# A change to a kernel

A Trainium2 kernel in Tile for eight cores. Each change is traced through the code before it is run; then its result is given, and at the end why.

## The inputs

From the reference program:

~~~python
kernel_name = 'mk_seq_preln_d2_jaxref_r8_064b3a'
~~~

The reference program's inputs, by name, type and shape, before any split over the cores:

~~~text
L0_attn_x: bfloat16 [32, 256, 128]
L0_attn_W_qkv: bfloat16 [16, 128, 24]
L0_attn_b_qkv: bfloat16 [16, 24]
L0_attn_W_proj: bfloat16 [128, 128]
L0_attn_b_proj: bfloat16 [128]
L0_ffn_Wg: bfloat16 [8, 128, 128]
L0_ffn_Wu: bfloat16 [8, 128, 128]
L0_ffn_Wd: bfloat16 [8, 128, 128]
L0_ffn_Wr: bfloat16 [128, 8]
L0_ffn_temperature: bfloat16 [1]
L1_attn_Wq: bfloat16 [128, 128]
L1_attn_Wk: bfloat16 [128, 128]
L1_attn_Wv: bfloat16 [128, 128]
L1_attn_Wo: bfloat16 [128, 128]
L1_attn_alibi_slopes: bfloat16 [16]
L1_attn_power: bfloat16 [1]
L1_ffn_w_gate: bfloat16 [352, 128]
L1_ffn_w_up: bfloat16 [352, 128]
L1_ffn_w_down: bfloat16 [128, 352]
~~~

## The kernel

This version passes the check below. Lines that stand in the diff are not repeated here, as marked.

~~~python
import math
import numpy as np
import concourse.bass as bass
import concourse.tile as tile
from concourse import mybir
dt = mybir.dt
# ... lines 7 to 17 stand in the diff
    c[:, C_ID:C_ID + 128] = np.eye(128)
    for j in range(4):
        c[:, C_MK + j] = ((p // 8) % 4 == j)
    c[:, C_U:C_U + 128] = (p[:, None] > np.arange(128)[None, :])
    c[:, C_Q:C_Q + 256] = np.arange(256)[None, :]
    for g in range(4):
# ... lines 24 to 29 stand in the diff
    for e in range(8):
        c[e, e, :] = 1.0
        c[e + 8, e, :] = 1.0
    return c.reshape(16, 1024)
def _iota_table():
    c = np.zeros((128, 32), np.float32)
    c[:, :] = np.tile(8.0 - np.arange(8), 4)[None, :]
    return c
GC = 1.0 / math.e
GL = 0.5 - math.log(4.0 / 3.0)
GU = 0.5
MS = 2.0 ** -10
LS = math.exp(-4.0)
PS = 2.0 ** 15
def kernel(tc, ins, outs):
    nc = tc.nc
    with nc.allow_low_precision(reason="fp16/bf16 operands chosen per stage"):
        _body(tc, nc, ins, outs)
def _body(tc, nc, ins, outs):
    import contextlib
    es = contextlib.ExitStack()
    with es:
        cst = es.enter_context(tc.sbuf_pool(name="cst", bufs=1))
        wk = es.enter_context(tc.sbuf_pool(name="wk", bufs=2))
        wo = es.enter_context(tc.sbuf_pool(name="wo", bufs=1))
        sm = es.enter_context(tc.sbuf_pool(name="sm", bufs=2))
        psS = es.enter_context(tc.psum_pool(name="psS", bufs=2))
        psM = es.enter_context(tc.psum_pool(name="psM", bufs=4))
        def S_tile():
            return psS.tile([128, 1024], F32, name="S")
        def M_tile(d=F32):
# ... lines 61 to 75 stand in the diff
                pass
            nc.gpsimd.dma_start(bqk[:, 0:1], ins["L0_attn_b_qkv"][:, 8:16].unsqueeze(2))
            nc.gpsimd.dma_start(bqk[:, 1:2], ins["L0_attn_b_qkv"][:, 0:8].unsqueeze(2))
        brow = cst.tile([1, 256], BF, name="brow")
        nc.gpsimd.dma_start(brow[:, 0:128].rearrange("o (h e) -> o h e", h=16), ins["L0_attn_b_qkv"][:, 16:24].unsqueeze(0))
        nc.gpsimd.dma_start(brow[:, 128:256], ins["L0_attn_b_proj"][:].unsqueeze(0))
        wg = cst.tile([128, 8, 128], BF, name="wg")
        wu = cst.tile([128, 8, 128], BF, name="wu")
        wdb = cst.tile([128, 8, 128], BF, name="wdb")
        nc.sync.dma_start(wg[:], ins["L0_ffn_Wg"].rearrange("e d i -> d e i"))
# ... lines 86 to 92 stand in the diff
        slb = cst.tile([16, 1], BF, name="slb")
# ... lines 94 to 100 stand in the diff
        for i, n in enumerate(("gate", "up")):
            for r in range(3):
                rows = min(128, 352 - 128 * r)
                nc.sync.dma_start(w4b[0:rows, i * 384 + r * 128:i * 384 + r * 128 + 128], ins["L1_ffn_w_" + n][128 * r:128 * r + rows, :])
# ... lines 105 to 114 stand in the diff
        nc.gpsimd.tensor_copy(identb[:], ident)
        id2k = cst.tile([128, 128], F16, name="id2k")
        nc.gpsimd.tensor_scalar(id2k[:], ident, 2.0 / MS, 0.0, O.mult, O.add)
        epsc = cst.tile([128, 4], F32, name="epsc")
        nc.vector.memset(epsc[:, 0:1], 1e-5)
        nc.vector.memset(epsc[:, 1:2], LS)
        nc.vector.memset(epsc[:, 2:3], 0.5 * LS)
        nc.vector.memset(epsc[:, 3:4], 15.0 * math.log(2.0))
        eps_ln, b_y, b_z, b_p = (epsc[:, i:i + 1] for i in range(4))
        sc32 = cst.tile([128, 4], F32, name="sc32")
        nc.vector.tensor_copy(sc32[:, 0:2], scal[:])
# ... lines 126 to 165 stand in the diff
            ps = M_tile()
# ... lines 167 to 186 stand in the diff
                nc.scalar.activation(qt[:], qp[:], A.Identity, bias=qbias)
# ... lines 188 to 293 stand in the diff
            nc.scalar.activation(hi[:], ps[:], A.Copy)
            nc.vector.tensor_tensor(lo[:], ps[:], hi[:], O.subtract)
            lg = M_tile()
# ... lines 297 to 302 stand in the diff
            def s1(n):
                return sm.tile([128, 4], F32, name=n)
            def bc(a):
                return a[:].unsqueeze(2).broadcast_to([128, 4, 8])
            inh = s8("inh")
            nc.scalar.activation(inh[:], lg[:, 0:32].rearrange("p (t e) -> p t e", t=4), A.Exp, scale=ninvT)
            V.tensor_scalar(inh[:], inh[:], 1.0, None, O.add)
            V.reciprocal(inh[:], inh[:])
            zone = s8("zone")
            V.tensor_scalar(zone[:], inh[:], GL, None, O.is_ge)
            V.scalar_tensor_tensor(zone[:], inh[:], GU, zone[:], O.is_le, O.mult)
            dist = s8("dist")
            V.tensor_scalar(dist[:], inh[:], GC, None, O.subtract)
            V.scalar_tensor_tensor(dist[:], dist[:], -1.0, dist[:], O.mult, O.max)
            w = s8("w")
            nc.scalar.activation(w[:], dist[:], A.Exp, scale=-10.0)
            fb = s8("fb")
            nc.scalar.activation(fb[:], dist[:], A.Exp, scale=-1.0 / 0.3)
            V.tensor_tensor(w[:], w[:], zone[:], O.mult)
            ws = s1("ws")
            V.tensor_reduce(ws[:], w[:], AX, O.add)
            no = s1("no")
            V.tensor_scalar(no[:], ws[:], 1e-8, None, O.is_lt)
            mx, key, msk, m2, cur = s1("mx"), s8("key"), s8("msk"), s8("m2"), s8("cur")
            src = fb
            for rnd in range(2):
                V.tensor_reduce(mx[:], src[:], AX, O.max)
                V.tensor_tensor(key[:], src[:], bc(mx), O.is_equal)
                V.tensor_tensor(key[:], key[:], io32[:], O.mult)
                V.tensor_reduce(mx[:], key[:], AX, O.max)
                V.tensor_tensor(m2[:], key[:], bc(mx), O.is_equal)
                if rnd == 0:
                    V.tensor_copy(msk[:], m2[:])
                    V.scalar_tensor_tensor(cur[:], m2[:], -4.0, fb[:], O.mult, O.add)
                    src = cur
                else:
                    V.tensor_tensor(msk[:], msk[:], m2[:], O.add)
            V.tensor_tensor(fb[:], fb[:], msk[:], O.mult)
            V.tensor_tensor(fb[:], fb[:], bc(no), O.mult)
            V.tensor_scalar(no[:], no[:], -1.0, 1.0, O.mult, O.add)
            V.tensor_tensor(w[:], w[:], bc(no), O.mult)
            V.tensor_tensor(w[:], w[:], fb[:], O.add)
            V.tensor_reduce(ws[:], w[:], AX, O.add)
            V.tensor_scalar(ws[:], ws[:], 1e-8, None, O.max)
            V.reciprocal(ws[:], ws[:])
            w16 = sm.tile([128, 4, 2, 8], F32, name="w16")
            whb = sm.tile([128, 4, 8], BF, name="whb")
            V.tensor_tensor(w[:], w[:], bc(ws), O.mult)
            V.tensor_copy(whb[:], w[:])
            V.tensor_copy(w16[:, :, 0, :], whb[:])
            V.tensor_tensor(w16[:, :, 1, :], w[:], whb[:], O.subtract)
            wps = M_tile()
            for t in range(4):
# ... lines 356 to 385 stand in the diff
            sc = pool.tile([128, nb], F32, name="sc" + tg)
            nc.vector.tensor_scalar(sc[:], am[:], 1.0 / 6.0, 1e-12, O.mult, O.max)
            rs = pool.tile([128, nb], F32, name="rs" + tg)
# ... lines 389 to 440 stand in the diff
            nsl = pr.tile([16, 1], F32, name="nsl")
            nc.vector.tensor_copy(sl32[:], slb[:])
            nc.vector.tensor_scalar(nsl[:], sl32[:], -1.0, None, O.mult)
            f = pr.tile([16, 256], F32, name="f")
            hl = pr.tile([16, 3, 256], BF, name="hl")
            nc.gpsimd.tensor_scalar(f[:], c32[0:16, C_Q:C_Q + 256], sl32[:], 0.0, O.mult, O.add)
            nc.gpsimd.tensor_copy(hl[:, 0], f[:])
            nc.gpsimd.tensor_tensor(hl[:, 1], f[:], hl[:, 0], O.subtract)
            nc.gpsimd.tensor_scalar(hl[:, 2], c32[0:16, C_Q:C_Q + 256], 0.0, nsl[:], O.mult, O.add)
            for g in range(4):
                for r in range(3):
                    nc.gpsimd.dma_start(qaug[32 * g + r:32 * g + r + 1], hl[4 * g:4 * g + 4, r, :])
            ucm = cst.tile([128, 256], F16, name="ucm")
            cc = pr.tile([128, 1], F32, name="cc")
            lf = pr.tile([128, 1], F32, name="lf")
            nc.vector.memset(lf[:], math.log(0.5) - math.log(10001.0))
            nc.scalar.activation(cc[:], lf[:], A.Exp, scale=power, bias=b_p)
# ... lines 458 to 466 stand in the diff
                for c in range(3):
                    nn = min(128, 352 - 128 * c)
                    nc.tensor.transpose(ps[:, 128 * c:128 * c + nn], qwf[0:nn, 384 * i + 128 * c:384 * i + 128 * c + 128], ident[0:nn, 0:nn])
                nc.vector.tensor_copy(wgT[:, i, :], ps[:, 0:352])
            ps = M_tile()
            for c in range(3):
                nn = min(128, 352 - 128 * c)
# ... lines 474 to 489 stand in the diff
~~~

## The check

Each version is built for the chip and then run in the instruction-level simulator with its race detector on. The run must end, and the outputs must be finite and agree with the reference within bounds. A version can fail by a data race, a semaphore race, a deadlock, NaN or inf, wrong values, a read of memory that it has not written, or a refusal by the build. The simulator fills memory that was never written with NaN and refuses most reads of bytes that still belong to an earlier tile. Tile gives a tile its slot at its first write; tiles of one tag take their slots in the order in which the code first writes them, while other ready work may be reordered; a deadlock over slots is found when the kernel is built.

## Change 1, to the kernel above

~~~diff
--- before.py
+++ after.py
@@ -7,11 +7,11 @@
 A = mybir.ActivationFunctionType
 O = mybir.AluOpType
 AX = mybir.AxisListType.X
-F32, F16, BF = dt.float32, dt.float16, dt.bfloat16
+F32, F16, BF, FR = dt.float32, dt.float16, dt.bfloat16, dt.float32r
 def input_shard_spec():
     return {"L0_attn_x": (("core_a", "core_b", "hbm"), None, None)}
-C_ID, C_MK, C_U, C_Q, C_KR = 0, 128, 132, 260, 516
-C_N = 644
+C_ID, C_MK, C_U, C_Q, C_KR, C_KD = 0, 128, 132, 260, 516, 644
+C_N = 772
 def _const_table():
     c = np.zeros((128, C_N), np.float32)
     p = np.arange(128)
@@ -24,6 +24,8 @@
         c[32 * g, C_KR:C_KR + 128] = 1.0
         c[32 * g + 1, C_KR:C_KR + 128] = 1.0
         c[32 * g + 2, C_KR:C_KR + 128] = np.arange(128)
+        c[32 * g:32 * g + 2, C_KD:C_KD + 128] = 1.0
+        c[32 * g + 2, C_KD:C_KD + 128] = np.arange(128) % 64
     return c
 def _onehot_table():
     c = np.zeros((16, 8, 128), np.float32)
@@ -61,15 +63,17 @@
             if d == F32:
                 return psM.tile([128, 512], F32, name="M", tag="M")
             return psM.tile([128, 1024], d, name="Mb", tag="M")
+        es.enter_context(tc.manual_schedule(engines={mybir.EngineType.Activation}))
+        nc.scalar.preload_act_table_set("natural_log_exp_and_others")
         x = cst.tile([128, 8, 128], BF, name="x")
         nc.sync.dma_start(x[:], ins["L0_attn_x"].rearrange("b (t p) d -> p (b t) d", p=128))
         ctab = nc.inline_tensor(_const_table(), name="ctab")
         c32 = cst.tile([128, C_N], F32, name="c32")
-        nc.scalar.dma_start(c32[:], ctab[:])
+        nc.sync.dma_start(c32[:], ctab[:])
         wqkv = cst.tile([128, 16, 24], BF, name="wqkv")
         nc.sync.dma_start(wqkv[:], ins["L0_attn_W_qkv"].rearrange("h d e -> d h e"))
         wp0b = cst.tile([128, 128], BF, name="wp0b")
-        nc.scalar.dma_start(wp0b[:], ins["L0_attn_W_proj"][:, :])
+        nc.sync.dma_start(wp0b[:], ins["L0_attn_W_proj"][:, :])
         bqk = cst.tile([128, 2], BF, name="bqk")
         with nc.allow_non_contiguous_dma(reason="small bias"):
             for h in range(16):
@@ -86,7 +90,7 @@
         nc.sync.dma_start(wu[:], ins["L0_ffn_Wu"].rearrange("e d i -> d e i"))
         nc.sync.dma_start(wdb[:], ins["L0_ffn_Wd"].rearrange("e i d -> i e d"))
         wr = cst.tile([128, 8], BF, name="wr")
-        nc.scalar.dma_start(wr[:], ins["L0_ffn_Wr"][:, :])
+        nc.sync.dma_start(wr[:], ins["L0_ffn_Wr"][:, :])
         scal = cst.tile([128, 2], BF, name="scal")
         nc.gpsimd.dma_start(scal[:, 0:1], ins["L0_ffn_temperature"][:].unsqueeze(0).broadcast_to([128, 1]))
         nc.gpsimd.dma_start(scal[:, 1:2], ins["L1_attn_power"][:].unsqueeze(0).broadcast_to([128, 1]))
@@ -94,7 +98,7 @@
         nc.gpsimd.dma_start(slb[:], ins["L1_attn_alibi_slopes"][:].unsqueeze(1))
         w1b = cst.tile([128, 4, 128], BF, name="w1b")
         for i, n in enumerate(("Wq", "Wk", "Wv", "Wo")):
-            nc.scalar.dma_start(w1b[:, i, :], ins["L1_attn_" + n][:, :])
+            nc.sync.dma_start(w1b[:, i, :], ins["L1_attn_" + n][:, :])
         w4b = cst.tile([128, 1120], BF, name="w4b")
         nc.gpsimd.memset(w4b[:, 256:384], 0.0)
         nc.gpsimd.memset(w4b[:, 640:768], 0.0)
@@ -105,10 +109,10 @@
         nc.sync.dma_start(w4b[:, 768:1120], ins["L1_ffn_w_down"][:, :])
         oh32 = cst.tile([16, 1024], F32, name="oh32")
         otab = nc.inline_tensor(_onehot_table(), name="otab")
-        nc.scalar.dma_start(oh32[:], otab[:])
+        nc.sync.dma_start(oh32[:], otab[:])
         itab = nc.inline_tensor(_iota_table(), name="itab")
         io32 = cst.tile([128, 4, 8], F32, name="io32")
-        nc.scalar.dma_start(io32[:].rearrange("p a b -> p (a b)"), itab[:])
+        nc.sync.dma_start(io32[:].rearrange("p a b -> p (a b)"), itab[:])
         ident = c32[:, C_ID:C_ID + 128]
         mk = c32[:, C_MK:C_MK + 4]
         identb = cst.tile([128, 128], BF, name="identb")
@@ -126,40 +130,43 @@
         nc.vector.reciprocal(sc32[:, 2:3], sc32[:, 0:1])
         nc.vector.tensor_scalar(sc32[:, 2:3], sc32[:, 2:3], -1.0, None, O.mult)
         ninvT, power = sc32[:, 2:3], sc32[:, 1:2]
-        wq0 = cst.tile([128, 128], F32, name="wq0")
-        wk0 = cst.tile([128, 128], F32, name="wk0")
-        wv0 = cst.tile([128, 128], F32, name="wv0")
+        wq0 = cst.tile([128, 128], FR, name="wq0")
+        wk0 = cst.tile([128, 128], FR, name="wk0")
+        wv0 = cst.tile([128, 128], FR, name="wv0")
         for w, o in ((wk0, 0), (wq0, 8), (wv0, 16)):
             nc.vector.tensor_copy(w[:].rearrange("p (h e) -> p h e", h=16), wqkv[:, :, o:o + 8])
-        wp0 = cst.tile([128, 128], F32, name="wp0")
+        wp0 = cst.tile([128, 128], FR, name="wp0")
         nc.gpsimd.tensor_copy(wp0[:], wp0b[:])
         bqk32 = cst.tile([128, 2], F32, name="bqk32")
         nc.vector.tensor_copy(bqk32[:], bqk[:])
-        ones = cst.tile([1, 128], F32, name="ones")
-        nc.vector.memset(ones[:], 1.0)
-        brow32 = cst.tile([1, 256], F32, name="brow32")
+        ones = cst.tile([1, 128], FR, name="ones")
+        nc.vector.tensor_scalar(ones[:], c32[0:1, 0:128], 0.0, 1.0, O.mult, O.add)
+        brow32 = cst.tile([1, 256], FR, name="brow32")
         nc.vector.tensor_copy(brow32[:], brow[:])
-        wd = cst.tile([128, 8, 128], F32, name="wd")
+        wd = cst.tile([128, 8, 128], FR, name="wd")
         nc.gpsimd.tensor_copy(wd[:], wdb[:])
         oh = cst.tile([16, 8, 128], BF, name="oh")
         nc.gpsimd.tensor_copy(oh[:].rearrange("p a b -> p (a b)"), oh32[:])
         kaug = cst.tile([128, 128], BF, name="kaug")
         nc.gpsimd.tensor_copy(kaug[:], c32[:, C_KR:C_KR + 128])
+        kaugd = cst.tile([128, 128], BF, name="kaugd")
+        nc.gpsimd.tensor_copy(kaugd[:], c32[:, C_KD:C_KD + 128])
         Vx = [cst.tile([128, 8, 16, 9], F16, name=f"Vx{i}") for i in range(2)]
-        for v in Vx:
+        Vm = [cst.tile([128, 4, 16, 9], F16, name=f"Vm{i}") for i in range(2)]
+        for v in Vx + Vm:
             nc.gpsimd.memset(v[:, :, :, 8:9], 1.0)
-        def layernorm(src, hf):
-            st = sm.tile([128, 4, 6], F32, name="st")
-            mv = sm.tile([128, 4, 2], F32, name="mv")
-            for t in range(4):
+        def layernorm(src, n):
+            st = sm.tile([128, n, 6], F32, name=f"st{n}")
+            mv = sm.tile([128, n, 2], F32, name=f"mv{n}")
+            for t in range(n):
                 nc.vector.bn_stats(st[:, t, :], src(t))
                 nc.vector.bn_aggr(mv[:, t, :], st[:, t, :])
-            r = sm.tile([128, 4, 2], F32, name="r")
+            r = sm.tile([128, n, 2], F32, name=f"r{n}")
             nc.scalar.activation(r[:, :, 0], mv[:, :, 1], A.Ln, bias=eps_ln)
             nc.scalar.activation(r[:, :, 0], r[:, :, 0], A.Exp, scale=-0.5)
             nc.vector.scalar_tensor_tensor(r[:, :, 1], mv[:, :, 0], -1.0, r[:, :, 0], O.mult, O.mult)
-            xn = wk.tile([128, 4, 128], F32, name="xn")
-            for t in range(4):
+            xn = wk.tile([128, n, 128], F32, name=f"xn{n}")
+            for t in range(n):
                 nc.gpsimd.tensor_scalar(xn[:, t, :], src(t), r[:, t, 0:1], r[:, t, 1:2], O.mult, O.add)
             return xn
         def transpose4(xn):
@@ -167,20 +174,16 @@
             for t in range(4):
                 nc.tensor.transpose(ps[:, 128 * t:128 * t + 128], xn[:, t, :], ident)
             return ps
-        def qkv(hf, xn, wq, wk_, wv, qscale, qbias, kbias, vx, vbias):
+        def qkv(hf, xn, wq, wk_, wv, qscale, qbias, kbias, vx, vm, vbias):
             ps = transpose4(xn)
-            xT = wk.tile([128, 512], F32, name="xT")
+            xT = wk.tile([128, 512], FR, name="xT")
             nc.vector.tensor_copy(xT[:], ps[:])
+            xTm = wk.tile([128, 2, 2, 64], FR, name="xTm")
+            nc.gpsimd.tensor_copy(xTm[:], xT[:].rearrange("p (b k c) -> p b k c", b=2, k=4)[:, :, 0::2, :])
             qp = M_tile()
             nc.tensor.matmul(qp[:], wq, xT[:], start=True, stop=True)
             kp = M_tile()
             nc.tensor.matmul(kp[:], wk_, xT[:], start=True, stop=True)
-            vp = M_tile()
-            for t in range(4):
-                o = vp[:, 128 * t:128 * t + 128]
-                nc.tensor.matmul(o, xT[:, 128 * t:128 * t + 128], wv, start=True, stop=vbias is None)
-                if vbias is not None:
-                    nc.tensor.matmul(o, ones[:], vbias, start=False, stop=True)
             qt = wk.tile([128, 512], F16, name="qt")
             kt = wk.tile([128, 512], F16, name="kt")
             if qbias is not None:
@@ -188,106 +191,158 @@
                 nc.scalar.activation(kt[:], kp[:], A.Identity, bias=kbias)
             else:
                 nc.scalar.activation(qt[:], qp[:], A.Copy, scale=qscale)
-                nc.scalar.activation(kt[:], kp[:], A.Copy)
-            nc.vector.tensor_copy(vx[:, 4 * hf:4 * hf + 4, :, 0:8], vp[:].rearrange("p (t h e) -> p t h e", t=4, h=16))
+                nc.vector.tensor_copy(kt[:], kp[:])
             qm = wk.tile([128, 4, 512], F16, name="qm")
             for j in range(4):
                 nc.vector.tensor_scalar(qm[:, j, :], qt[:], mk[:, j:j + 1], None, O.mult)
+            vp = M_tile()
+            for t in range(4):
+                o = vp[:, 128 * t:128 * t + 128]
+                nc.tensor.matmul(o, xT[:, 128 * t:128 * t + 128], wv, start=True, stop=vbias is None)
+                if vbias is not None:
+                    nc.tensor.matmul(o, ones[:], vbias, start=False, stop=True)
+            nc.vector.tensor_copy(vx[:, 4 * hf:4 * hf + 4, :, 0:8], vp[:].rearrange("p (t h e) -> p t h e", t=4, h=16))
+            vp = M_tile()
+            for b in range(2):
+                o = vp[:, 128 * b:128 * b + 128]
+                nc.tensor.matmul(o, xTm[:, b].rearrange("p k c -> p (k c)"), wv, start=True, stop=vbias is None)
+                if vbias is not None:
+                    nc.tensor.matmul(o, ones[:], vbias, start=False, stop=True)
+            nc.vector.tensor_copy(vm[:, 2 * hf:2 * hf + 2, :, 0:8], vp[:, 0:256].rearrange("p (t h e) -> p t h e", t=2, h=16))
             return qm, kt
-        def scores(ps, gi, g, j0, nj, kt, qm, k0, q0, nq, aug):
-            o = ps[:, 512 * gi:512 * gi + 512]
-            nc.tensor.matmul(o, kt[32 * g:32 * g + 32, k0:k0 + 128], qm[32 * g:32 * g + 32, j0:j0 + nj, q0:q0 + nq],
-                             start=True, stop=aug is None, tile_position=(32 * g, 0))
-            if aug is not None:
-                nc.tensor.matmul(o, kaug[32 * g:32 * g + 3, :], aug[32 * g:32 * g + 3, j0:j0 + nj, 0:nq],
-                                 start=False, stop=True, tile_position=(32 * g, 0))
-        def attention(hf, b, qm, kt, vx, layer):
+        def attention(hf, b, qm, kt, vx, vm, layer):
             T0 = b * 256
-            P0 = wk.tile([128, 4, 4, 256], F16, name="P0")
-            P1 = wk.tile([128, 4, 4, 128], F16, name="P1")
-            aug = qaug if layer else None
-            for gp in range(2):
-                for sub in range(3):
+            PA = wk.tile([128, 16, 128], F16, name="PA")
+            PB = wk.tile([128, 4, 2, 4, 64], F16, name="PB")
+            PD = wk.tile([128, 4, 4, 64], F16, name="PD")
+            MM = nc.tensor.matmul
+            pend = []
+            def K(g, k0, m):
+                return kt[32 * g:32 * g + 32, T0 + k0:T0 + k0 + m]
+            def Q(g, q0, n):
+                return qm[32 * g:32 * g + 32, :, T0 + q0:T0 + q0 + n]
+            def bias(o, g, lhs, q0, n):
+                if layer:
+                    MM(o, lhs[32 * g:32 * g + 3, :], qaug[32 * g:32 * g + 3, :, q0:q0 + n], start=False, stop=True,
+                       tile_position=(32 * g, 0), skip_group_check=True)
+            def finish(z, n, dst, kind, gp):
+                if layer:
+                    nc.scalar.activation(dst, z[:, 0:n], A.Exp, bias=b_p, scale=power)
+                if kind == 1:
+                    dd = PB[:, 2 * gp:2 * gp + 2].rearrange("p g y j q -> p (g y j) q")
+                    nc.gpsimd.affine_select(dd, dd, pattern=[[0, 16], [1, 64]], compare_op=O.is_ge, fill=0.0, base=64, channel_multiplier=-1)
+                elif kind == 2:
+                    for hh in range(2):
+                        dd = PD[64 * hh:64 * hh + 64, 2 * gp:2 * gp + 2].rearrange("p g j q -> p (g j) q")
+                        nc.gpsimd.affine_select(dd, dd, pattern=[[0, 8], [1, 64]], compare_op=O.is_ge, fill=0.0, base=0, channel_multiplier=-1)
+            for kind in range(3):
+                for gp in range(2):
                     ps = S_tile()
+                    n = 512 if kind == 2 else 1024
+                    w = n // 2
                     for gi in range(2):
                         g = 2 * gp + gi
-                        if sub < 2:
-                            scores(ps, gi, g, 2 * sub, 2, kt, qm, T0, T0, 256, aug)
+                        o = ps[:, 512 * gi:512 * gi + 512]
+                        tp = (32 * g, 0)
+                        if kind == 0:
+                            MM(o, K(g, 0, 128), Q(g, 128, 128), start=True, stop=True, tile_position=tp, skip_group_check=True)
+                            bias(o, g, kaug, 128, 128)
+                        elif kind == 1:
+                            MM(o[:, 0:256], K(g, 0, 128), Q(g, 64, 64), start=True, stop=True, tile_position=tp, skip_group_check=True)
+                            bias(o[:, 0:256], g, kaug, 64, 64)
+                            MM(o[:, 256:512], K(g, 128, 128), Q(g, 192, 64), start=False, stop=True, tile_position=tp, skip_group_check=True)
+                            bias(o[:, 256:512], g, kaug, 64, 64)
                         else:
-                            scores(ps, gi, g, 0, 4, kt, qm, T0 + 128, T0 + 128, 128, aug)
-                    if sub < 2:
-                        dst = P0[:, 2 * gp:2 * gp + 2, 2 * sub:2 * sub + 2, :]
-                        dd = P0[:, 2 * gp:2 * gp + 2, 2 * sub:2 * sub + 2, 0:128]
-                        src = ps[:].rearrange("p (g j q) -> p g j q", g=2, j=2)
-                        pat = [[0, 2], [0, 2], [1, 128]]
+                            MM(o[0:64, 0:256], K(g, 0, 64), Q(g, 0, 64), start=True, stop=True, tile_position=tp, skip_group_check=True)
+                            MM(o[64:128, 0:256], K(g, 128, 64), Q(g, 128, 64), start=True, stop=True, tile_position=(32 * g, 64), skip_group_check=True)
+                            bias(o[:, 0:256], g, kaugd, 0, 64)
+                    src = ps[:].rearrange("p (g c) -> p g c", g=2)[:, :, 0:w]
+                    if kind == 0:
+                        dst = PA[:, 8 * gp:8 * gp + 8, :].rearrange("p h q -> p (h q)")
+                    elif kind == 1:
+                        dst = PB[:, 2 * gp:2 * gp + 2].rearrange("p g y j q -> p (g y j q)")
                     else:
-                        dst = P1[:, 2 * gp:2 * gp + 2, :, :]
-                        dd = dst
-                        src = ps[:].rearrange("p (g j q) -> p g j q", g=2, j=4)
-                        pat = [[0, 2], [0, 4], [1, 128]]
+                        dst = PD[:, 2 * gp:2 * gp + 2].rearrange("p g j q -> p (g j q)")
                     if layer == 0:
-                        nc.scalar.activation(dst, src, A.Exp, scale=1.0 / math.sqrt(8.0))
+                        nc.scalar.activation(dst.rearrange("p (g c) -> p g c", g=2), src, A.Exp, scale=1.0 / math.sqrt(8.0))
+                        finish(None, n, dst, kind, gp)
                     else:
                         M = wk.tile([128, 1024], F16, name="Mr")
-                        nc.vector.tensor_scalar(M[:], ps[:], -MS, 0.0, O.mult, O.max)
+                        nc.vector.tensor_scalar(M[:, 0:n].rearrange("p (g c) -> p g c", g=2), src, -MS, 0.0, O.mult, O.max)
                         for gi in range(2):
-                            nc.tensor.matmul(ps[:, 512 * gi:512 * gi + 512], id2k[:], M[:, 512 * gi:512 * gi + 512], start=False, stop=True, skip_group_check=True)
+                            MM(ps[:, 512 * gi:512 * gi + w], id2k[:], M[:, w * gi:w * gi + w], start=False, stop=True, skip_group_check=True)
                         y = wk.tile([128, 1024], F16, name="y")
                         z = wk.tile([128, 1024], F16, name="z")
-                        nc.scalar.activation(z[:], M[:], A.Ln, bias=b_z, scale=LS / MS)
-                        nc.scalar.activation(y[:], ps[:], A.Ln, bias=b_y, scale=LS)
-                        nc.vector.tensor_tensor(z[:], z[:], y[:], O.subtract)
-                        nc.scalar.activation(dst, z[:].rearrange("p (g j q) -> p g j q", g=2, j=src.shape[2]), A.Exp, bias=b_p, scale=power)
-                    nc.gpsimd.affine_select(dd, dd, pattern=pat, compare_op=O.is_ge, fill=0.0, base=0, channel_multiplier=-1)
-            t0 = 4 * hf + 2 * b
-            op = M_tile()
-            ov = op[:, 0:288].rearrange("p (t h e) -> p t h e", t=2, h=16)
+                        nc.scalar.activation(z[:, 0:n], M[:, 0:n], A.Ln, bias=b_z, scale=LS / MS)
+                        nc.scalar.activation(y[:, 0:n].rearrange("p (g c) -> p g c", g=2), src, A.Ln, bias=b_y, scale=LS)
+                        nc.vector.tensor_tensor(z[:, 0:n], z[:, 0:n], y[:, 0:n], O.subtract)
+                        if pend:
+                            finish(*pend.pop())
+                        pend.append((z, n, dst, kind, gp))
+                    yield
+            if pend:
+                finish(*pend.pop())
+            yield
+            bb = 2 * hf + b
+            t0 = 2 * bb
+            O0, O1 = M_tile(), M_tile()
+            o0 = O0[:, 0:144].rearrange("p (h e) -> p h e", h=16)
+            o1 = O1[:, 0:144].rearrange("p (h e) -> p h e", h=16)
+            kw = {"skip_group_check": True}
+            v0 = vx[:, t0].rearrange("p h e -> p (h e)")
+            v1 = vx[:, t0 + 1].rearrange("p h e -> p (h e)")
             if layer:
-                nc.tensor.matmul(ov[:, 0].rearrange("p h e -> p (h e)"), ucm[:, 0:128], vx[:, t0].rearrange("p h e -> p (h e)"), start=True, stop=False, skip_group_check=True)
-                nc.tensor.matmul(ov[:, 0].rearrange("p h e -> p (h e)"), ucm[:, 128:256], vx[:, t0 + 1].rearrange("p h e -> p (h e)"), start=False, stop=False, skip_group_check=True)
-                nc.tensor.matmul(ov[:, 1].rearrange("p h e -> p (h e)"), ucm[:, 0:128], vx[:, t0 + 1].rearrange("p h e -> p (h e)"), start=False, stop=False, skip_group_check=True)
+                MM(O0[:, 0:144], ucm[:, 0:128], v0, start=True, stop=False, **kw)
+                MM(O0[:, 0:144], ucm[:, 128:256], v1, start=False, stop=False, **kw)
+                MM(O1[:, 0:144], ucm[:, 0:128], v1, start=True, stop=False, **kw)
+            f = not layer
+            for h in range(16):
+                MM(o1[:, h, :], PA[:, h, :], vx[:, t0, h, :], start=f and h == 0, stop=True, **kw)
             for h in range(16):
                 g, j = h // 4, h % 4
-                st = layer == 0
-                kw = {} if st else {"skip_group_check": True}
-                nc.tensor.matmul(ov[:, 0, h, :], P0[:, g, j, 0:128], vx[:, t0, h, :], start=st, stop=True, **kw)
-                nc.tensor.matmul(ov[:, 1, h, :], P0[:, g, j, 128:256], vx[:, t0, h, :], start=st, stop=False, **kw)
-                nc.tensor.matmul(ov[:, 1, h, :], P1[:, g, j, :], vx[:, t0 + 1, h, :], start=False, stop=True, **kw)
-            rl = sm.tile([128, 2, 16], F32, name="rl")
-            if layer:
-                nc.vector.tensor_scalar(rl[:], ov[:, :, :, 8], 1e-6 * PS, None, O.add)
-                nc.vector.reciprocal(rl[:], rl[:])
-            else:
-                nc.vector.reciprocal(rl[:], ov[:, :, :, 8])
+                MM(o0[64:128, h, :], PB[:, g, 0, j, :], vx[:, t0, h, :], start=f and h == 0, stop=True, tile_position=(0, 64), **kw)
+                MM(o1[64:128, h, :], PB[:, g, 1, j, :], vx[:, t0 + 1, h, :], start=False, stop=True, tile_position=(0, 64), **kw)
+            for h in range(16):
+                g, j = h // 4, h % 4
+                MM(o0[0:64, h, :], PD[0:64, g, j, :], vm[0:64, bb, h, :], start=f and h == 0, stop=True, tile_position=(0, 0), **kw)
+                MM(o1[0:64, h, :], PD[64:128, g, j, :], vm[64:128, bb, h, :], start=False, stop=True, tile_position=(64, 0), **kw)
             at = wk.tile([128, 2, 128], F32, name="at")
-            for t in range(2):
-                nc.vector.tensor_tensor(at[:, t].rearrange("p (h e) -> p h e", h=16), ov[:, t, :, 0:8], rl[:, t].unsqueeze(2).broadcast_to([128, 16, 8]), O.mult)
+            for t, o in enumerate((o0, o1)):
+                rl = sm.tile([128, 16], F32, name="rl")
+                if layer:
+                    nc.vector.tensor_scalar(rl[:], o[:, :, 8], 1e-6 * PS, None, O.add)
+                    nc.vector.reciprocal(rl[:], rl[:])
+                else:
+                    nc.vector.reciprocal(rl[:], o[:, :, 8])
+                nc.vector.tensor_tensor(at[:, t].rearrange("p (h e) -> p h e", h=16), o[:, :, 0:8], rl[:].unsqueeze(2).broadcast_to([128, 16, 8]), O.mult)
             tp = M_tile()
             for t in range(2):
                 nc.tensor.transpose(tp[:, 128 * t:128 * t + 128], at[:, t, :], ident)
-            aT = wk.tile([128, 256], F32, name="aT")
+            aT = wk.tile([128, 256], FR, name="aT")
             nc.vector.tensor_copy(aT[:], tp[:, 0:256])
             pp = M_tile()
-            wproj = wo1 if layer else wp0[:]
+            wproj = wt1[:, 3, :] if layer else wp0[:]
             for t in range(2):
                 o = pp[:, 128 * t:128 * t + 128]
-                nc.tensor.matmul(o, aT[:, 128 * t:128 * t + 128], wproj, start=True, stop=bool(layer))
+                MM(o, aT[:, 128 * t:128 * t + 128], wproj, start=True, stop=bool(layer))
                 if not layer:
-                    nc.tensor.matmul(o, ones[:], brow32[:, 128:256], start=False, stop=True)
+                    MM(o, ones[:], brow32[:, 128:256], start=False, stop=True)
             res = x if layer == 0 else x2
             nxt = x1 if layer == 0 else x3
             nc.vector.tensor_tensor(nxt[:, t0:t0 + 2, :], pp[:, 0:256].rearrange("p (t d) -> p t d", t=2), res[:, t0:t0 + 2, :], O.add)
+            yield
         x1 = cst.tile([128, 8, 128], F32, name="x1")
         x2 = cst.tile([128, 8, 128], F32, name="x2")
         x3 = cst.tile([128, 8, 128], F32, name="x3")
         yo = cst.tile([128, 8, 128], BF, name="yo")
         def L0(hf):
-            xn = layernorm(lambda t: x[:, 4 * hf + t, :], hf)
-            qm, kt = qkv(hf, xn, wq0[:], wk0[:], wv0[:], 1.0, bqk32[:, 0:1], bqk32[:, 1:2], Vx[0], brow32[:, 0:128])
+            xn = layernorm(lambda t: x[:, 4 * hf + t, :], 4)
+            qm, kt = qkv(hf, xn, wq0[:], wk0[:], wv0[:], 1.0, bqk32[:, 0:1], bqk32[:, 1:2], Vx[0], Vm[0], brow32[:, 0:128])
+            yield
             for b in range(2):
-                attention(hf, b, qm, kt, Vx[0], 0)
-        def moe(hf):
-            xn = layernorm(lambda t: x1[:, 4 * hf + t, :], hf)
+                yield from attention(hf, b, qm, kt, Vx[0], Vm[0], 0)
+        def moe_front(hf, st):
+            xn = layernorm(lambda t: x1[:, 4 * hf + t, :], 4)
             ps = transpose4(xn)
             hi = wk.tile([128, 512], BF, name="hi")
             lo = wk.tile([128, 512], BF, name="lo")
@@ -297,6 +352,7 @@
             for t in range(4):
                 nc.tensor.matmul(lg[:, 8 * t:8 * t + 8], hi[:, 128 * t:128 * t + 128], wr[:], start=True, stop=False)
                 nc.tensor.matmul(lg[:, 8 * t:8 * t + 8], lo[:, 128 * t:128 * t + 128], wr[:], start=False, stop=True)
+            yield
             V = nc.vector
             def s8(n):
                 return sm.tile([128, 4, 8], F32, name=n)
@@ -356,30 +412,40 @@
                 nc.tensor.transpose(wps[0:16, 128 * t:128 * t + 128], w16[:, t].rearrange("p a e -> p (a e)"), ident)
             wT = wk.tile([16, 512], BF, name="wT")
             V.tensor_copy(wT[:], wps[0:16, :])
+            st[hf] = (hi, lo, wT)
+            yield
+        def moe_gate(hf, st):
+            hi, lo, wT = st[hf]
+            s = wk.tile([128, 8, 512], F32, name="s")
+            for e in range(8):
+                g = M_tile()
+                nc.tensor.matmul(g[:], wg[:, e, :], hi[:], start=True, stop=False)
+                nc.tensor.matmul(g[:], wg[:, e, :], lo[:], start=False, stop=True)
+                nc.scalar.activation(s[:, e, :], g[:], A.Silu)
+                yield
+            st[hf] = (hi, lo, wT, s)
+        def moe_up(hf, st):
+            hi, lo, wT, s = st[hf]
             acc = M_tile()
             for e in range(8):
-                gu = S_tile()
-                for i, wm in enumerate((wg, wu)):
-                    o = gu[:, 512 * i:512 * i + 512]
-                    nc.tensor.matmul(o, wm[:, e, :], hi[:], start=True, stop=False)
-                    nc.tensor.matmul(o, wm[:, e, :], lo[:], start=False, stop=True)
+                u = M_tile()
+                nc.tensor.matmul(u[:], wu[:, e, :], hi[:], start=True, stop=False)
+                nc.tensor.matmul(u[:], wu[:, e, :], lo[:], start=False, stop=True)
                 wb = M_tile()
                 nc.tensor.matmul(wb[:], oh[:, e, :], wT[:], start=True, stop=True)
-                s = wk.tile([128, 512], F32, name="s")
-                nc.scalar.activation(s[:], gu[:, 0:512], A.Silu)
-                nc.vector.tensor_tensor(s[:], s[:], gu[:, 512:1024], O.mult)
-                h = wk.tile([128, 512], F32, name="h")
-                nc.vector.tensor_tensor(h[:], s[:], wb[:], O.mult)
+                nc.vector.tensor_tensor(s[:, e, :], s[:, e, :], u[:], O.mult)
+                h = wk.tile([128, 512], FR, name="h")
+                nc.vector.tensor_tensor(h[:], s[:, e, :], wb[:], O.mult)
                 for t in range(4):
                     nc.tensor.matmul(acc[:, 128 * t:128 * t + 128], h[:, 128 * t:128 * t + 128], wd[:, e, :],
                                      start=(e == 0 and t == 0), stop=(e == 7), skip_group_check=True)
+                yield
             nc.vector.tensor_tensor(x2[:, 4 * hf:4 * hf + 4, :], acc[:].rearrange("p (t d) -> p t d", t=4), x1[:, 4 * hf:4 * hf + 4, :], O.add)
-        def L1(hf):
-            xn = layernorm(lambda t: x2[:, 4 * hf + t, :], hf)
-            qm, kt = qkv(hf, xn, wt1[:, 0, :], wt1[:, 1, :], wt1[:, 2, :], -16.0 / math.sqrt(8.0), None, None, Vx[1], None)
-            for b in range(2):
-                attention(hf, b, qm, kt, Vx[1], 1)
-        def quant(src3, nb, pool, D, U, mask, cc, outd, tg):
+            yield
+        def L1_pre(hf):
+            xn = layernorm(lambda t: x2[:, 4 * hf + t, :], 4)
+            return qkv(hf, xn, wt1[:, 0, :], wt1[:, 1, :], wt1[:, 2, :], -16.0 / math.sqrt(8.0), None, None, Vx[1], Vm[1], None)
+        def quant(src3, nb, pool, D, U, mask, cc, outd, tg, E1, E2):
             n = nb * 16
             am = pool.tile([128, nb], F32, name="am" + tg)
             nc.vector.tensor_reduce(am[:], src3, AX, O.max, apply_absolute_value=True)
@@ -389,52 +455,62 @@
             nc.vector.reciprocal(rs[:], sc[:])
             nc.vector.tensor_scalar(rs[:], rs[:], 1.0 - 2.0 ** -20, None, O.mult)
             xq = pool.tile([128, nb, 16], D, name="xq" + tg)
-            nc.vector.tensor_tensor(xq[:], src3, rs[:].unsqueeze(2).broadcast_to([128, nb, 16]), O.mult)
+            E1.tensor_tensor(xq[:], src3, rs[:].unsqueeze(2).broadcast_to([128, nb, 16]), O.mult)
             P = pool.tile([128, nb, 16], D, name="P" + tg)
             nc.vector.tensor_scalar(P[:].bitcast(U), xq[:].bitcast(U), mask, None, O.bitwise_and)
             nc.vector.tensor_scalar(P[:], P[:], 1.0, cc, O.max, O.mult)
             nc.vector.tensor_tensor(xq[:], xq[:], P[:], O.add)
             nc.vector.tensor_tensor(xq[:], xq[:], P[:], O.subtract)
             q = pool.tile([128, nb, 16], outd, name="q" + tg)
-            nc.vector.tensor_tensor(q[:], xq[:], sc[:].unsqueeze(2).broadcast_to([128, nb, 16]), O.mult)
+            E2.tensor_tensor(q[:], xq[:], sc[:].unsqueeze(2).broadcast_to([128, nb, 16]), O.mult)
             return q
-        def ffn(hf):
-            xn = layernorm(lambda t: x3[:, 4 * hf + t, :], hf)
-            q = quant(xn[:].rearrange("p t (n k) -> p (t n) k", k=16), 32, wk, F32, dt.int32, 0x7F800000, 1.5 * 2.0 ** 22, F32, "x")
+        def ffn_front(b):
+            xn = layernorm(lambda t: x3[:, 2 * b + t, :], 2)
+            q = quant(xn[:].rearrange("p t (n k) -> p (t n) k", k=16), 16, wk, F32, dt.int32, 0x7F800000, 1.5 * 2.0 ** 22, F32, "x", nc.gpsimd, nc.gpsimd)
             ps = M_tile()
-            for t in range(4):
+            for t in range(2):
                 nc.tensor.transpose(ps[:, 128 * t:128 * t + 128], q[:, 8 * t:8 * t + 8, :].rearrange("p n k -> p (n k)"), ident)
-            qT = wk.tile([128, 512], F32, name="qT")
-            nc.vector.tensor_copy(qT[:], ps[:])
-            h = wo.tile([128, 4, 352], F32, name="h3")
-            for t in range(4):
-                gu = S_tile()
-                nc.tensor.matmul(gu[:, 0:352], qT[:, 128 * t:128 * t + 128], wgT[:, 0, :], start=True, stop=True)
-                nc.tensor.matmul(gu[:, 512:864], qT[:, 128 * t:128 * t + 128], wgT[:, 1, :], start=True, stop=True)
+            qT = wk.tile([128, 256], FR, name="qT")
+            nc.vector.tensor_copy(qT[:], ps[:, 0:256])
+            return qT
+        def ffn_mid(b, qT):
+            h = wk.tile([128, 2, 352], F32, name="h3")
+            for t in range(2):
+                g, u = M_tile(), M_tile()
+                nc.tensor.matmul(g[:, 0:352], qT[:, 128 * t:128 * t + 128], wgT[:, 0, :], start=True, stop=True)
+                nc.tensor.matmul(u[:, 0:352], qT[:, 128 * t:128 * t + 128], wgT[:, 1, :], start=True, stop=True)
                 s = wk.tile([128, 352], F32, name="s3")
-                nc.scalar.activation(s[:], gu[:, 0:352], A.Silu)
-                nc.vector.tensor_tensor(h[:, t, :], s[:], gu[:, 512:864], O.mult)
-            hq = quant(h[:].rearrange("p t (n k) -> p (t n) k", k=16), 88, wo, F16, dt.uint16, 0x7C00, 1.5 * 2.0 ** 9, BF, "h")
+                nc.scalar.activation(s[:], g[:, 0:352], A.Silu)
+                nc.vector.tensor_tensor(h[:, t, :], s[:], u[:, 0:352], O.mult)
+            return h
+        def ffn_tail(b, h):
+            hq = quant(h[:].rearrange("p t (n k) -> p (t n) k", k=16), 44, wk, F16, dt.uint16, 0x7C00, 1.5 * 2.0 ** 9, BF, "h", nc.gpsimd, nc.gpsimd)
+            hqf = hq[:].rearrange("p n k -> p (n k)")
             acc = M_tile()
-            for t in range(4):
+            for t in range(2):
                 tp = M_tile(BF)
                 hT = wk.tile([128, 3, 128], BF, name="hT")
                 for c in range(3):
                     nn = min(128, 352 - 128 * c)
-                    nc.tensor.transpose(tp[0:nn, 128 * c:128 * c + 128], hq[:].rearrange("p n k -> p (n k)")[:, 352 * t + 128 * c:352 * t + 128 * c + nn], identb[:])
+                    nc.tensor.transpose(tp[0:nn, 128 * c:128 * c + 128], hqf[:, 352 * t + 128 * c:352 * t + 128 * c + nn], identb[:])
                 nc.vector.tensor_copy(hT[:, 0:2, :], tp[:, 0:256].rearrange("p (c q) -> p c q", c=2))
                 nc.vector.tensor_copy(hT[0:96, 2, :], tp[0:96, 256:384])
                 for c in range(3):
                     nn = min(128, 352 - 128 * c)
                     nc.tensor.matmul(acc[:, 128 * t:128 * t + 128], hT[0:nn, c, :], wdT[0:nn, c, :], start=c == 0, stop=c == 2)
-            nc.vector.tensor_tensor(yo[:, 4 * hf:4 * hf + 4, :], acc[:].rearrange("p (t d) -> p t d", t=4), x3[:, 4 * hf:4 * hf + 4, :], O.add)
-        L0(0)
-        wt1 = cst.tile([128, 4, 128], F32, name="wt1")
+            nc.vector.tensor_tensor(yo[:, 2 * b:2 * b + 2, :], acc[:, 0:256].rearrange("p (t d) -> p t d", t=2), x3[:, 2 * b:2 * b + 2, :], O.add)
+        def drain(*gens):
+            gens = list(gens)
+            while gens:
+                for g in list(gens):
+                    if next(g, "end") == "end":
+                        gens.remove(g)
+        drain(L0(0))
+        wt1 = cst.tile([128, 4, 128], FR, name="wt1")
         wps = M_tile(BF)
         for i in range(4):
             nc.tensor.transpose(wps[:, 128 * i:128 * i + 128], w1b[:, i, :], identb[:])
         nc.vector.tensor_copy(wt1[:].rearrange("p a b -> p (a b)"), wps[:, 0:512])
-        wo1 = wt1[:, 3, :]
         qaug = cst.tile([128, 4, 256], BF, name="qaug")
         with tc.sbuf_pool(name="prep", bufs=1) as pr:
             sl32 = pr.tile([16, 1], F32, name="sl32")
@@ -458,9 +534,9 @@
             nc.vector.tensor_scalar(ucm[:, 0:128], c32[:, C_U:C_U + 128], cc[:], None, O.mult)
             nc.vector.memset(ucm[:, 128:256], 1.0)
             nc.vector.tensor_scalar(ucm[:, 128:256], ucm[:, 128:256], cc[:], None, O.mult)
-            qw = quant(w4b[:].rearrange("p (n k) -> p n k", k=16), 70, pr, F32, dt.int32, 0x7F800000, 1.5 * 2.0 ** 22, F32, "w")
+            qw = quant(w4b[:].rearrange("p (n k) -> p n k", k=16), 70, pr, F32, dt.int32, 0x7F800000, 1.5 * 2.0 ** 22, F32, "w", nc.vector, nc.vector)
             qwf = qw[:].rearrange("p n k -> p (n k)")
-            wgT = cst.tile([128, 2, 352], F32, name="wgT")
+            wgT = cst.tile([128, 2, 352], FR, name="wgT")
             wdT = cst.tile([128, 3, 128], BF, name="wdT")
             for i in range(2):
                 ps = M_tile()
@@ -474,16 +550,50 @@
                 nc.tensor.transpose(ps[0:nn, 128 * c:128 * c + 128], qwf[:, 768 + 128 * c:768 + 128 * c + nn], ident)
             nc.vector.tensor_copy(wdT[:, 0:2, :], ps[:, 0:256].rearrange("p (c q) -> p c q", c=2))
             nc.vector.tensor_copy(wdT[0:96, 2, :], ps[0:96, 256:384])
-        moe(0)
-        L0(1)
-        L1(0)
-        moe(1)
-        ffn(0)
-        L1(1)
-        ffn(1)
-        every = cst.tile([128, 8, 1024], BF, name="every")
-        with tc.collective(replica_groups=[list(range(8))], shared_outs=[every[:]], sems=1) as cc_:
-            (recv,) = cc_.sems
-            cc_.remote_dma_broadcast_einops(every[:], yo[:].rearrange("p t d -> p (t d)"), remote_sem=recv, repeat="R p f -> S p R f")
-            cc_.wait_inc(recv, 16, acquire=[every[:]])
-        nc.sync.dma_start(outs[0].rearrange("(r b) (t p) d -> p (r b t) d", r=8, p=128), every[:].rearrange("p r (t d) -> p (r t) d", d=128))
+        every = cst.tile([128, 4, 8, 256], BF, name="every")
+        def gather(b):
+            src = yo[:, 2 * b:2 * b + 2, :].rearrange("p t d -> p (t d)")
+            dst = every[:, b]
+            with tc.collective(replica_groups=[list(range(8))], shared_outs=[dst], sems=1) as cc_:
+                (recv,) = cc_.sems
+                cc_.remote_dma_broadcast_einops(dst, src, remote_sem=recv, repeat="R p f -> S p R f")
+                cc_.wait_inc(recv, 16, acquire=[dst])
+            o = outs[0].rearrange("(r b) (t p) d -> b p r t d", r=8, p=128)
+            for t in range(2):
+                nc.sync.dma_start(o[b, :, :, t], dst.rearrange("p r (t d) -> p r t d", d=128)[:, :, t])
+        LNEXP = "natural_log_exp_and_others"
+        st = {}
+        drain(L0(1), moe_front(0, st))
+        drain(moe_front(1, st))
+        nc.scalar.preload_act_table_set("silu_and_others")
+        drain(moe_gate(0, st))
+        drain(moe_gate(1, st))
+        nc.scalar.preload_act_table_set(LNEXP)
+        drain(moe_up(0, st))
+        q0 = L1_pre(0)
+        def L1b(hf, q):
+            for b in range(2):
+                yield from attention(hf, b, q[0], q[1], Vx[1], Vm[1], 1)
+        drain(L1b(0, q0), moe_up(1, st))
+        q1 = L1_pre(1)
+        fr = {}
+        def ffront(bs):
+            for b in bs:
+                fr[b] = ffn_front(b)
+                yield
+        def ftail(bs):
+            for b in bs:
+                ffn_tail(b, fr[b])
+                gather(b)
+                yield
+        def mids(bs):
+            nc.scalar.preload_act_table_set("silu_and_others")
+            for b in bs:
+                fr[b] = ffn_mid(b, fr[b])
+        drain(attention(1, 0, q1[0], q1[1], Vx[1], Vm[1], 1), ffront((0, 1)))
+        mids((0, 1))
+        nc.scalar.preload_act_table_set(LNEXP)
+        drain(attention(1, 1, q1[0], q1[1], Vx[1], Vm[1], 1), ftail((0, 1)), ffront((2,)))
+        fr[3] = ffn_front(3)
+        mids((2, 3))
+        drain(ftail((2, 3)))
~~~

### Trace

1. Hunks in order.
 - Constants: `FR` added; `C_KD` at 644, `C_N` 772; the table gains rows 32g..32g+2 in columns 644..771.
 - `manual_schedule` for Activation, one table preload, and scalar-queue loads moved to `nc.sync`.
 - Projection weights, `ones`, `brow32`, `wd` become FR; `kaugd` and `Vm` are new.
 - `layernorm` takes n; `qkv` adds `xTm` and fills `vm`.
 - `attention` becomes a generator with PA, PB, PD, three kinds, a `pend` list and two output banks O0, O1.
 - `moe` splits into front, gate and up; `ffn` splits into front, mid and tail by two tiles.
 - `wt1`, `wgT` become FR; `every` becomes [128,4,8,256], with four gathers run through `drain`, the first two interleaved with attention.

2. Does `c32` hold what `kaugd` reads? `C_KD:C_KD + 128` is 644..771 and C_N is 772. Group g=3 writes rows 96, 97 and 98. Rows 32g and 32g+1 are 1, row 32g+2 is p % 64. The copy casts values up to 63, exact in bf16. In bounds.

3. `ones` is now `tensor_scalar(ones[:], c32[0:1, 0:128], 0.0, 1.0, O.mult, O.add)`. The source is the identity's first row, finite and loaded by the moved DMA, so the result is 1.0 in 128 places.

4. `Vm` is memset only at column 8; who writes 0..7? `vm[:, 2 * hf:2 * hf + 2, :, 0:8]` is written from `vp[:, 0:256]`. `xTm` takes `[:, :, 0::2, :]` of four 64-column chunks, so chunks 0 and 2: tokens 0..63 and 128..191. Partitions 0..63 of vm are therefore tokens 0..63 and partitions 64..127 tokens 128..191, which is what `vm[0:64, bb]` and `vm[64:128, bb]` need with bb = 2·hf+b.

5. Does the block split cover the causal triangle of 256 queries?
 - PA: keys 0..127, queries 128..255, no mask needed.
 - PB y=0: keys 0..127, queries 64..127, kept where 64+c−p ≥ 0. y=1 is the same shifted by 128.
 - PD lower half: keys and queries 0..63. Upper half: 128..191, kept where c−p ≥ 0 within the half.
 Queries 0..63 see only keys 0..63, and 128..191 see PA plus keys 128..191. All causal pairs occur once. The PD mask presumes the channel index restarts at the slice's first partition; the Trainium skill does not say how that select counts channels.

6. Biases depend on q−k. Kind 1, second half uses `kaug` and q0=64 for keys 128+p, queries 192+c: the difference is 64+c−p either way. Kind 2 uses `kaugd` with p % 64 and q0=0, matching both halves. Masked entries get zero and the `ucm` products supply the constant for later keys as before.

7. Scores in PSUM: can one start erase another? Each `gi` has its own 512-column bank. Kind 1 starts columns 0:256, which clears the bank; columns 256:512 then use start=False on clear bits and overwrite. Their bias adds. In kind 2 the starts cover partitions 0..63 and 64..127, separate quadrants; the Trainium skill's "PSUM — Partial Sum Buffer" limits the clearing to written quadrants. The id2k products add on 0:w, all written. Nothing is erased.

8. Outputs, layer 0. O1: `PA` at h=0 starts over all four quadrants; h=1..15 overwrite clear columns. PB y=1 and the upper PD add. O0: h=0 starts quadrants 2–3 through PB, then 0–1 through PD. Column 15·9+8 = 143 is inside 0:144. In layer 1 the `ucm` products start both banks over all partitions and everything else adds. Both reads cover written columns only.

9. Row tiles: O1 receives PB from (0,64) and then PD from (64,0). The skill's PSUM page gives the measured collision as the same bank and quadrant; here partitions are 64..127 against 0..63. At h=15 to h=0 one O0 product lies between them. Same-quadrant PA writes use the whole array and come much earlier. The page also quotes a stricter bank-wide rule, so a small doubt stays. The loop's alternating (0,0) and (64,0) products go to different banks.

10. Does `pend` break z's two slots? Trip 0 writes z0 and queues it. Trip 1 writes z1, then `finish` reads z0. Trip 2 reuses z0's slot after that read. Trip 5 leaves z5, finished after the loop, before PA/PB/PD are consumed. ACT order is the code order, and no wait points forward.

11. PSUM slots M, four. In `drain(L1b(0, q0), moe_up(1, st))`, acc lives from e=0 to the ninth step. With O0 and O1 open, that is three; tp is the fourth, after `at` has read O0 and O1. u, wb, acc are three at e=7. In `moe_front`, lg crosses one yield while attention uses S tiles. Nothing needs a fifth.

12. wk lifetimes. `st[hf]` keeps hi, lo, wT, s for two halves in two slots. qT of b=0,1 are read by `mids((0, 1))` before b=2,3 write; h3 of 0,1 are read by `ftail` before `mids((2, 3))`. x3 tiles 4,5 come from attention(1,0), drained before `ffront((2,))`.

13. Tables: every Ln/Exp group is under LNEXP; Silu in `moe_gate` and `mids` follows its own preload. After `mids((2, 3))` no Silu, Ln or Exp remains.

14. Space, by tags in bytes: cst about 77,100; wk 65,536 plus about 770 of quant scalars, twice, about 132,600; sm about 3,800. That sums to about 213,500, against 212,992 usable by the skill's SBUF page. `prep` adds about 17,000 while open. If every tag were reserved for the whole kernel, this would not fit. But slots are given at first write: `s`, `h`, `every` and the ffn tags are first written after `prep` closes, and many cst tiles are dead by then. Whether dead bytes return across tags is not printed, so the total gives a serious risk, not a certain refusal.

15. Gathers: `yo` for b is written by `ffn_tail` before `gather(b)`; each uses its own `every[:, b]` and its own sem, waited at 16. The output index covers b 0..3 and t 0..1 once.

16. Weighing: indices, starts, slots and tables close. Ranked doubts are the SBUF total first, then the row-tile overlap in O1, then the PD mask's channel origin. The riskiest new access is the (64,0) product into O1, closed by its `o1[0:64, h, :]` quadrants. The forecast is a pass, with the space total as the main danger.

Verdict before the run: it passes the check (chance of passing: 60 in 100).

### Result

The version was refused by the build.

~~~text
ValueError: Not enough space for pool "sm" with 3.75 kb per partition, max_allocated=0 in MemoryType.SB. There was 3.03125 kb per partition left
Pool allocated at kernel.py:74
~~~

## Trying a fix

Step 14 found it. The whole-kernel reservation it doubted is real: cst takes 75.3125 kb and wk 129.5 kb, so 3.03125 kb remain for sm's 3.75 kb. The same shortage would next meet prep's 16,992 bytes.

~~~diff
--- before.py
+++ after.py
@@ -108,5 +108,5 @@
                 nc.sync.dma_start(w4b[0:rows, i * 384 + r * 128:i * 384 + r * 128 + 128], ins["L1_ffn_w_" + n][128 * r:128 * r + rows, :])
         nc.sync.dma_start(w4b[:, 768:1120], ins["L1_ffn_w_down"][:, :])
-        oh32 = cst.tile([16, 1024], F32, name="oh32")
+        oh32 = wk.tile([16, 1024], F32, name="oh32", tag="qm")
         otab = nc.inline_tensor(_onehot_table(), name="otab")
         nc.sync.dma_start(oh32[:], otab[:])
@@ -417,5 +417,5 @@
         def moe_gate(hf, st):
             hi, lo, wT = st[hf]
-            s = wk.tile([128, 8, 512], F32, name="s")
+            s = sg.tile([128, 8, 512], F32, name="s")
             for e in range(8):
                 g = M_tile()
@@ -551,4 +551,5 @@
             nc.vector.tensor_copy(wdT[:, 0:2, :], ps[:, 0:256].rearrange("p (c q) -> p c q", c=2))
             nc.vector.tensor_copy(wdT[0:96, 2, :], ps[0:96, 256:384])
+        sg = es.enter_context(tc.sbuf_pool(name="sg", bufs=2))
         every = cst.tile([128, 4, 8, 256], BF, name="every")
         def gather(b):
~~~

Pool sg opens after prep closes, so its 32,768 bytes reuse prep's range; oh32 shares a qm slot of equal size, saving 4,096. The base becomes 176,704 bytes, the peak 209,472, below about 212,800. oh32 is last read before the second layer-0 half needs its slot, and s is first written well after prep. The new waits point backwards. The remaining risk is a hidden second fault, such as the row tiles in O1. Chance of passing: 66 in 100.

The patched version passed the check.

The run confirms that `cst`, `wk`, `sm` and either `prep` or `sg` fit, and that the results agree; the patched version was not run on a chip. The patch cures the fault. It adds waits: a `qm` slot waits for `oh32`, and `s` for all users of `prep`'s tiles. Neither hunk was tested alone, and no run shows `prep`'s own refusal. By the sums both are needed: `sg` without the `oh32` hunk needs 213,568 bytes, and the `oh32` hunk alone leaves 209,472 open when `prep` asks for 16,992.

## Why change 1 failed

A pool's size is the sum over its tags, each counted at its largest tile, padded to 32 bytes and times `bufs`; it is not the size of the tiles alive together. Pools open at the same time each keep their own bytes. Before the change these lines were protected by size: `s` took 2048 bytes in each of two slots, and the change makes that 16,384. A pool opened after `prep` has closed can take over its range, which, with the 4,096 bytes that the `oh32` hunk gives back, is why `sg` fits.

On a chip. The build refuses this version, so no program exists and nothing reaches a chip.

The trace in hindsight. Step 14 had the fault in hand and let it go: it found a deficit before `prep` was counted. It then argued that "slots are given at first write" and that many `cst` tiles are dead by then. When a slot within a tag is assigned says nothing about whether one pool's bytes can serve another pool. Each `cst` tile has its own name, hence its own tag, in a pool entered once through `es.enter_context` and open to the end. Nothing printed lets `sm` take those bytes.

The step also did not add up exactly, although the total lay within 600 bytes of the limit that it used: 77,120 + 132,608 + 3840 = 213,568, over by 576 on its own terms. The message's numbers put the limit at 212,832, so the shortage was 736 bytes. Step 16 then kept the space total only as a "main danger" behind a pass.

The step was right to count `prep`. The patched version leaves that pool's size as it is and makes room under it. The row-tile doubt of step 9 and the channel-origin doubt of step 5 concern lines that the patch leaves unchanged, and that version passed the check.

To carry over. When a change enlarges a tile or adds a tag, add up every tag of every open pool, times its buffers, in bytes padded to 32, and treat a total over the limit as a refusal. Do not credit bytes of dead tiles in one pool to another pool that is open at the same time.
